# A change to a kernel

A Trainium2 kernel in raw Bass. Each change is traced through the code before it is run; then its result is given, and at the end why.

## The inputs

From the reference program:

~~~python
kernel_name = 'mk_macaron_d1_jaxref_r4_932f1e'
_drawn_inputs = setup_inputs
def setup_inputs(seed: int=0):
    np.random.seed(seed)
    _w = jnp.asarray
    def _L0_attn_setup():
        import jax, jax.numpy as jnp
        from jax import lax
        import numpy as np
        INPUT_DIM, STATE_DIM, CONV_K, EXPAND = (256, 16, 4, 2)
        INNER = INPUT_DIM * EXPAND
        BATCH, SEQ = (2, 512)
        key = jax.random.key(seed)
        ks = jax.random.split(key, 6)
        x = jax.random.normal(ks[0], (BATCH, SEQ, INPUT_DIM), jnp.float32)
        W_in = jax.random.normal(ks[1], (2 * INNER, INPUT_DIM), jnp.float32) * 0.02
        conv_w = jax.random.normal(ks[2], (INNER, 1, CONV_K), jnp.float32) * 0.1
        conv_b = jnp.zeros((INNER,), jnp.float32)
        A_log = jax.random.normal(ks[3], (INNER, STATE_DIM), jnp.float32)
        D = jnp.ones((INNER,), jnp.float32)
        W_out = jax.random.normal(ks[4], (INPUT_DIM, INNER), jnp.float32) * 0.02
        return {'x': x, 'W_in': W_in, 'conv_w': conv_w, 'conv_b': conv_b, 'A_log': A_log, 'D': D, 'W_out': W_out}
    _L0_attn_in = _L0_attn_setup()
    def _L0_ffn_setup():
        import jax, jax.numpy as jnp
        import numpy as np
        SINKHORN_ITERS = 8
        TEMPERATURE = 1.0
        EPS = 1e-06
        def sinkhorn(t):
            t = jnp.log(jnp.clip(t, EPS)) / TEMPERATURE
            for _ in range(SINKHORN_ITERS):
                t = t - jax.nn.logsumexp(t, axis=-2, keepdims=True)
                t = t - jax.nn.logsumexp(t, axis=-1, keepdims=True)
            return jnp.exp(t)
        key = jax.random.key(seed)
        k1, k2, k3 = jax.random.split(key, 3)
        B, N, D, E = (4, 1024, 256, 8)
        x = jax.random.normal(k1, (B, N, D), dtype=jnp.float32)
        gate_w = jax.random.normal(k2, (D, E), dtype=jnp.float32) * D ** (-0.5)
        experts = jax.random.normal(k3, (E, D, D), dtype=jnp.float32) * D ** (-0.5)
        return {'x': x, 'gate_w': gate_w, 'experts': experts}
    _L0_ffn_in = _L0_ffn_setup()
    _d = {'L0_attn_x': _L0_attn_in['x'], 'L0_attn_W_in': _L0_attn_in['W_in'], 'L0_attn_conv_w': _L0_attn_in['conv_w'], 'L0_attn_conv_b': _L0_attn_in['conv_b'], 'L0_attn_A_log': _L0_attn_in['A_log'], 'L0_attn_D': _L0_attn_in['D'], 'L0_attn_W_out': _L0_attn_in['W_out'], 'L0_ffn_gate_w': _L0_ffn_in['gate_w'], 'L0_ffn_experts': _L0_ffn_in['experts']}
    _x0 = _d['L0_attn_x']
    _d['L0_attn_x'] = jax.random.normal(jax.random.fold_in(jax.random.key(seed), 1), (8, 2048, 256), dtype=_x0.dtype)
    del _x0
    return _d
def setup_inputs(seed=0):
    import zlib
    import numpy as np
    out = dict(_drawn_inputs(seed))
    spreads = {'L0_attn_conv_b': (0.0, 0.1), 'L0_attn_D': (1.0, 0.592)}
    factors = {'L0_attn_A_log': 7.58}
    for name, (base, spread) in spreads.items():
        noise = np.random.default_rng([zlib.crc32(name.encode()), seed]).standard_normal(out[name].shape)
        drawn = base * np.exp(spread * noise) if base else spread * noise
        out[name] = jnp.asarray(drawn.astype(out[name].dtype))
    for name, factor in factors.items():
        out[name] = (out[name] * factor).astype(out[name].dtype)
    return out
~~~

## The kernel

This version passes the check below. Parts that the changes do not touch are left out, as marked.

~~~python
from contextlib import ExitStack
import numpy as np
import concourse.bass as bass
from concourse import mybir
ALU = mybir.AluOpType
ACT = mybir.ActivationFunctionType
F32 = mybir.dt.float32
BF16 = mybir.dt.bfloat16
I32 = mybir.dt.int32
U32 = mybir.dt.uint32
AX = mybir.AxisListType
P = 128
NB = 8
NT = 2048
D = 256
KD = D // P
T = NT // P
E = 8
M = NT // E
NH = M // P
SL = E * NH
R = NB * E
YR = E * (M + 1)
ITERS = 8
INNER = 512
J = INNER // P
N = 16
KC = 4
CH = 512
C = NT // CH
# ... lines 31 to 34 left out
def count(value):
    return max(value, 0) if isinstance(value, int) else value
def constants(nc, g, w, ctx):
    def sb(name, shape, dt=F32):
        return ctx.enter_context(nc.sbuf_tensor(name, shape, dt))
    g.ident = sb("ident", [P, P])
# ... lines 41 to 50 left out
    g.skip = sb("skip", [P, J])
# ... lines 52 to 55 left out
    g.passed_dve, g.passed_pool, g.passed_sp = (
        ctx.enter_context(nc.semaphore(n)) for n in ("passed_dve", "passed_pool", "passed_sp"))
# ... lines 58 to 102 left out
def route(nc, g, x, tag):
    x_in = x.rearrange("b (p t) d -> b p t d", t=T)
    xn_out = g.normed.rearrange("(b p t) d -> b p t d", p=P, t=T)
    with ExitStack() as ctx:
        def sb(name, shape, dt=F32):
            return ctx.enter_context(nc.sbuf_tensor(f"{name}_{tag}", shape, dt))
        def sem(name):
            return ctx.enter_context(nc.semaphore(f"{name}_{tag}"))
# ... lines 111 to 117 left out
def logits_stage(nc, g, x_in, xn_out, probs, tag, ctx):
    def sb(name, shape, dt=F32):
        return ctx.enter_context(nc.sbuf_tensor(f"{name}_{tag}", shape, dt))
    def sem(name):
        return ctx.enter_context(nc.semaphore(f"{name}_{tag}"))
# ... lines 123 to 131 left out
    ps_turn = [ctx.enter_context(nc.psum_tensor(f"ps_turn{u}_{tag}", [P, CH], F32)) for u in range(2)]
    ps_logit = [ctx.enter_context(nc.psum_tensor(f"ps_logit{u}_{tag}", [P, CH], F32)) for u in range(2)]
# ... lines 134 to 141 left out
    normed, turns_done, turned_copied, logits_done, probs_done = (
        sem(n) for n in ("normed", "turns_done", "turned_copied", "logits_done", "probs_done"))
# ... lines 144 to 208 left out
    def _(pe):
        def transpose(b, u, t):
            pe.wait_ge(normed, b * T + t + 1)
            if t >= 2:
                pe.wait_ge(turned_copied, count(b * T + t - 1))
            for k in range(KD):
                mm = nc.tensor.transpose(ps_turn[t % 2][:, k * P:(k + 1) * P],
                                         rows_[u][:, t, k * P:(k + 1) * P], g.ident[:])
            mm.then_inc(turns_done, 1)
        def logit(b, u, t):
# ... lines 219 to 221 left out
            for k in range(KD):
                mm = nc.tensor.matmul(ps_logit[u][:, t * E:(t + 1) * E], turned[t % 2][:, k, :],
# ... lines 224 to 234 left out
def sinkhorn_stage(nc, g, probs, tag, outer, ctx):
    def sb(name, shape, dt=F32, c=ctx):
        return c.enter_context(nc.sbuf_tensor(f"{name}_{tag}", shape, dt))
    def sem(name):
        return ctx.enter_context(nc.semaphore(f"{name}_{tag}"))
# ... lines 240 to 245 left out
    ps_sum = ctx.enter_context(nc.psum_tensor(f"ps_sum_{tag}", [P, CH], F32))
    ps_rows = [ctx.enter_context(nc.psum_tensor(f"ps_rows{i}_{tag}", [P, CH], F32)) for i in range(4)]
# ... lines 248 to 280 left out
    def _(pe):
        for i in range(ITERS):
# ... lines 283 to 285 left out
            for t in range(T):
                mm = nc.tensor.matmul(ps_sum[:, 0:R], g.ones[:], weighted[:, t, :],
# ... lines 288 to 294 left out
def top_stage(nc, g, rows, tag, ctx):
    def sb(name, shape, dt=F32):
        return ctx.enter_context(nc.sbuf_tensor(f"{name}_{tag}", shape, dt))
    def sem(name):
        return ctx.enter_context(nc.semaphore(f"{name}_{tag}"))
# ... lines 300 to 322 left out
    def _(dve):
# ... lines 324 to 355 left out
        for q in range(R * NH):
            if q >= NU:
                dve.wait_ge(part_used, count(q - NU + 1))
            nc.vector.tensor_scalar(at_part[q % NU][:], g.iota_col[:], part_f[:, q:q + 1],
                                    g.rank_of[:, q % NH:q % NH + 1], ALU.is_equal, ALU.mult
                                    ).then_inc(part_built, 1)
        dve.wait_ge(part_used, R * NH)
        ranks = ps_rank[:].rearrange("p (r t) -> p r t", t=T)
        step(nc.vector.scalar_tensor_tensor(key[:], ranks, float(E),
                                            g.expert_of[:].unsqueeze(2).to_broadcast([P, R, T]),
                                            ALU.mult, ALU.add))
        step(nc.vector.scalar_tensor_tensor(key[:], ranks, 0.0, key[:], ALU.is_gt, ALU.mult))
        step(nc.vector.tensor_reduce(won[:], key[:].rearrange("p (b e) t -> p b t e", e=E), AX.X, ALU.max))
        nc.vector.tensor_copy(g.token_row[:], won[:])
    @block.scalar
    def _(act):
        act.wait_ge(moved, 2)
        nc.scalar.mul(g.slot_gate[:].rearrange("p b (e h) -> p (b e) h", h=NH),
                      ps_v[:, 0:R * NH].rearrange("p (h r) -> p r h", h=NH), 0.5).then_inc(gate_copied, 1)
    @block.tensor
    def _(pe):
        pe.wait_ge(idx_conv, 1)
        for src, dst in ((idx_f, ps_t), (vals, ps_v)):
            for h in range(NH):
                mm = nc.tensor.transpose(dst[:, h * R:(h + 1) * R], src[:, h * P:(h + 1) * P],
                                         g.ident[0:R, 0:R])
            mm.then_inc(moved, 1)
        for q in range(R * NH):
            row = q // NH
            pe.wait_ge(part_built, q + 1)
            nc.tensor.matmul(ps_rank[:, row * T:(row + 1) * T], at_part[q % NU][:], at_tile[:, q, :],
                             start=(q % NH == 0), stop=(q % NH == NH - 1)).then_inc(part_used, 1)
def mixer(nc, g, x, ctx):
    def sb(name, shape, dt=F32):
        return ctx.enter_context(nc.sbuf_tensor(name, shape, dt))
    def sem(name):
        return ctx.enter_context(nc.semaphore(name))
    def ps(name):
# ... lines 394 to 404 stand in the diff
    xc = [sb(f"xc{i}", [P, NT]) for i in range(J)]
    res = [sb(f"res{i}", [P, NT]) for i in range(2)]
    delta = [sb(f"delta{i}", [P, NT]) for i in range(2)]
    drive = [sb(f"drive{i}", [P, NT]) for i in range(2)]
    x1 = sb("x1", [P, T, D])
    x1t = sb("x1t", [P, KD, NT])
    resid = [sb(f"resid{i}", [P, 2, D]) for i in range(NRES)]
    picked = [sb(f"picked{i}", [P, D]) for i in range(NX)]
    picked_t = [sb(f"picked_t{i}", [P, KD, P]) for i in range(2)]
    routed = [sb(f"routed{i}", [P, D]) for i in range(NY)]
    back = [sb(f"back{i}", [P, D]) for i in range(NK)]
    expert = [sb(f"expert{i}", [P, KD, D]) for i in range(2)]
    slot_now = sb("slot_now", [P, SL], I32)
    gate_now = sb("gate_now", [P, SL])
    row_now = sb("row_now", [P, T], I32)
    stats = sb("m_stats", [P, T, 6])
    moments = sb("m_moments", [P, T, 2])
    rstd = sb("m_rstd", [P, T])
    shift = sb("m_shift", [P, T])
# ... lines 424 to 430 stand in the diff
    setup = sem("m_setup")
    ssm_done, ssm_copied, conv_step, conv_done = (sem(n) for n in ("ssm_done", "ssm_copied", "conv_step", "conv_done"))
    res_done, res_copied, res_gated, xc_done, soft_step, soft_done, drive_done, delta_done = (
        sem(n) for n in ("res_done", "res_copied", "res_gated", "xc_done", "soft_step", "soft_done", "drive_done", "delta_done"))
    gated, y_done, out_done, out_added = (sem(n) for n in ("gated", "y_done", "out_done", "out_added"))
    now_set = sem("now_set")
    picked_in = [sem(f"picked_in{i}") for i in range(NX)]
    pick_turned, pick_copied, expert_done, routed_scaled = (
        sem(n) for n in ("pick_turned", "pick_copied", "expert_done", "routed_scaled"))
    expert_in = [sem(f"expert_in{i}") for i in range(2)]
    routed_out = [sem(f"routed_out{i}") for i in range(NY)]
    back_in = [sem(f"back_in{i}") for i in range(NK)]
    x_in, x1_added = sem("m_x_in"), sem("x1_added")
    x1_stored = [sem(f"x1_stored{i}") for i in range(2)]
    stats_done, moments_done, log_done, rstd_done, shift_done, normed, x1_turned, x1t_copied = (
        sem(n) for n in ("m_stats_done", "m_moments_done", "m_log_var_done", "m_rstd_done", "m_shift_done",
                         "m_normed", "x1_turned", "x1t_copied"))
    resid_in = [sem(f"resid_in{i}") for i in range(NRES)]
    x2_out = [sem(f"x2_out{i}") for i in range(NRES)]
    x_v = x.rearrange("b (p t) d -> b p t d", t=T)
    x1_v = g.x1.rearrange("(b p t) d -> b p t d", p=P, t=T)
    x2_v = g.x2.rearrange("b (p t) d -> b p t d", t=T)
# ... lines 453 to 465 stand in the diff
            body(b, False, False)
        body(NB - 1, False, True)
    block = ctx.enter_context(nc.Block())
    @block.sync
    def _(sp):
        def load_expert(nb, e):
            sp.wait_ge(expert_done, count(nb * SL + (e - 2) * NH + NH if e >= 2 else nb * SL))
            sp.dma_start(expert[e % 2][:], g.experts[e].rearrange("(k p) f -> p k f", p=P)
                         ).then_inc(expert_in[e % 2], 16)
        def load_x(nb):
            sp.dma_start(x1[:], x_v[bass.ds(nb, 1)].rearrange("a p t d -> p (a t) d")).then_inc(x_in, 16)
        def side(nb, first):
            for i in range(NK):
                sp.wait_ge(back_in[i], nb * 16 * (T // NK))
                sp.sem_inc(g.passed_sp, 1)
            for s in range(SL):
                e, h = s // NH, s % NH
                sp.wait_ge(routed_scaled, nb * SL + s + 1)
                sp.dma_start(routed_v[e, 1 + h * P:1 + (h + 1) * P, :],
                             routed[s % NY][:]).then_inc(routed_out[s % NY], 16)
# ... lines 486 to 493 stand in the diff
                sp.wait_ge(x1_added, nb * T + (i + 1) * TH)
                sp.dma_start(x1_v[bass.ds(nb, 1), :, i * TH:(i + 1) * TH, :].rearrange("a p t d -> p (a t) d"),
                             x1[:, i * TH:(i + 1) * TH, :]).then_inc(x1_stored[i], 16)
        def load_resid(b, r):
            sp.dma_start(resid[r % NRES][:], x1_v[bass.ds(b, 1), :, 2 * r:2 * r + 2, :].rearrange("a p t d -> p (a t) d")
                         ).then_inc(resid_in[r % NRES], 16)
        def load_resids(b):
            for i in range(2):
                sp.wait_ge(x1_stored[i], (b + 1) * 16)
                sp.sem_inc(g.passed_sp, 1)
            for r in range(NRES):
                sp.wait_ge(x2_out[r], b * 16 * (G2 // NRES))
                load_resid(b, r)
        def store_results(b):
            for r in range(G2):
                sp.wait_ge(out_added, b * G2 + r + 1)
                sp.dma_start(x2_v[bass.ds(b, 1), :, 2 * r:2 * r + 2, :].rearrange("a p t d -> p (a t) d"), resid[r % NRES][:]
                             ).then_inc(x2_out[r % NRES], 16)
                if r >= 1 and r + NRES - 1 < G2:
                    sp.wait_ge(x2_out[(r - 1) % NRES], (b * (G2 // NRES) + (r - 1) // NRES + 1) * 16)
                    load_resid(b, r + NRES - 1)
        def body(b, first, last):
            if not last:
                load_expert(b + 1, 0)
                load_expert(b + 1, 1)
            if not first:
                store_results(b - 1)
            if not last:
                side(b + 1, False)
            load_resids(b)
        load_x(0)
        load_expert(0, 0)
        load_expert(0, 1)
        side(0, True)
        batches(sp, body)
        store_results(NB - 1)
        for r in range(NRES):
            sp.wait_ge(x2_out[r], NB * 16 * (G2 // NRES))
    @block.gpsimd
    def _(pool):
        def pick(nb, s):
            if s == 0:
                pool.wait_ge(now_set, (nb + 1) * 3)
            pool.wait_ge(pick_turned, nb * SL + (s - NX + 1 if s >= NX else 0))
            pool.sem_inc(g.passed_pool, 1)
            nc.gpsimd.indirect_dma_start(
                out=picked[s % NX][:], out_offset=None, in_=g.normed,
                in_offset=bass.IndirectOffsetOnAxis(ap=slot_now[:, s:s + 1].bitcast(U32), axis=0)
            ).then_inc(picked_in[s % NX], 16)
        def bring_back(nb, t):
            if t == 0:
                for i in range(NY):
                    pool.wait_ge(routed_out[i], (nb + 1) * 16 * (SL // NY))
            pool.wait_ge(x1_added, nb * T + (t - NK + 1 if t >= NK else 0))
            pool.sem_inc(g.passed_pool, 1)
            nc.gpsimd.indirect_dma_start(
                out=back[t % NK][:], out_offset=None, in_=g.routed[0],
                in_offset=bass.IndirectOffsetOnAxis(ap=row_now[:, t:t + 1].bitcast(U32), axis=0)
            ).then_inc(back_in[t % NK], 16)
        def body(b, first, last):
            if not last:
                for s in range(NX):
                    pick(b + 1, s)
            for q in range(1, J * N, 2):
                pool.wait_ge(state_ready, b * J * N + q + 1)
                nc.gpsimd.tensor_tensor(state[q % NS][:], state[q % NS - 1][:], state[q % NS][:], ALU.add
                                        ).then_inc(pair_added, 1)
                if last:
                    continue
                for v in (q, q + 1):
                    if NX <= v - 1 < SL:
                        pick(b + 1, v - 1)
                    if BACK <= v < BACK + T:
# ... lines 567 to 573 left out
    def _(dve):
        def set_now(nb):
            for i in range(NK):
                dve.wait_ge(back_in[i], nb * 16 * (T // NK))
            nc.vector.tensor_copy(slot_now[:], g.slot_token[:, bass.ds(nb, 1), :].rearrange("p a s -> p (a s)")).then_inc(now_set, 1)
# ... lines 579 to 581 left out
        def add_routed(nb, t):
# ... lines 583 to 585 left out
            nc.vector.tensor_tensor(x1[:, t, :], x1[:, t, :], back[t % NK][:], ALU.add).then_inc(x1_added, 1)
            dve.wait_ge(x1_added, nb * T + t + 1)
            nc.vector.bn_stats(stats[:, t, :], x1[:, t, :]).then_inc(stats_done, 1)
        def aggregate(nb):
            dve.wait_ge(stats_done, (nb + 1) * T)
            dve.sem_inc(g.passed_dve, 1)
# ... lines 592 to 598 left out
        def normalise(nb, t):
            if t == 0:
                dve.wait_ge(shift_done, nb + 1)
            if t % TH == 0:
                dve.wait_ge(x1_stored[t // TH], (nb + 1) * 16)
            nc.vector.tensor_scalar(x1[:, t, :], x1[:, t, :], rstd[:, t:t + 1], shift[:, t:t + 1],
                                    ALU.mult, ALU.add).then_inc(normed, 1)
        def conv(b, j, taps):
            u = b * J + j
            v = delta[j % 2]
            for i in taps:
                k = KC - 1 - i
                if i == 0:
                    dve.wait_ge(ssm_copied, (u + 1) * C)
                    ins = nc.vector.tensor_scalar(v[:], conv_in[:, k:k + NT], g.conv_w[:, j, k:k + 1], None, ALU.mult)
                else:
                    dve.wait_ge(conv_step, u * (KC - 1) + i)
                    ins = nc.vector.scalar_tensor_tensor(v[:], conv_in[:, k:k + NT], g.conv_w[:, j, k:k + 1], v[:],
                                                         ALU.mult, ALU.add)
                ins.then_inc(conv_step if i < KC - 1 else conv_done, 1)
        def step_size(b, j):
            u = b * J + j
            dve.wait_ge(soft_done, u + 1)
            nc.vector.scalar_tensor_tensor(delta[j % 2][:], xc_now[j], 0.0, delta[j % 2][:], ALU.max, ALU.add
                                           ).then_inc(delta_done, 1)
        def combine(b, j):
            u = b * J + j
            dve.wait_ge(pair_used, b * (J * N // 2) + (j + 1) * (N // 2))
            dve.wait_ge(res_gated, u + 1)
            for c in range(C):
                s = slice(c * CH, (c + 1) * CH)
                nc.vector.tensor_tensor(res[j % 2][:, s], ps_sum[c][:], res[j % 2][:, s], ALU.mult).then_inc(gated, 1)
# ... lines 631 to 648 stand in the diff
            for j in range(J):
                for n in range(N):
                    q = j * N + n
                    if n == 0:
                        dve.wait_ge(drive_done, b * J + j + 1)
# ... lines 654 to 663 stand in the diff
                            conv(nb, nj, (n - conv_at(j),))
                        if n == silu_at(j) + 1:
                            step_size(nb, nj)
                    if last:
                        continue
                    if ADD <= q < ADD + T:
                        add_routed(b + 1, q - ADD)
# ... lines 671 to 680 left out
        for t in range(T):
            add_routed(0, t)
        aggregate(0)
        scales(0)
        for t in range(T):
            normalise(0, t)
        dve.wait_ge(setup, 2)
# ... lines 688 to 719 stand in the diff
            if c == 0:
                act.wait_ge(conv_done, u)
            nc.scalar.copy(conv_in[:, KC - 1 + c * CH:KC - 1 + (c + 1) * CH], ps_proj[c % 2][:]).then_inc(ssm_copied, 1)
        def copy_res(b, j, c):
            u = b * J + j
            act.wait_ge(res_done, u * C + c + 1)
            if c == 0:
                act.wait_ge(y_done, count(u - 1))
            nc.scalar.copy(res[j % 2][:, c * CH:(c + 1) * CH], ps_proj[c % 2][:]).then_inc(res_copied, 1)
        def gate_res(b, j):
            u = b * J + j
            act.wait_ge(res_copied, (u + 1) * C)
            nc.scalar.activation(res[j % 2][:], res[j % 2][:], ACT.Silu).then_inc(res_gated, 1)
# ... lines 733 to 742 stand in the diff
            act.wait_ge(xc_done, u + 1)
            nc.scalar.activation(delta[j % 2][:], xc_now[j], ACT.Abs).then_inc(soft_step, 1)
            nc.scalar.activation(drive[j % 2][:], xc_now[j], ACT.Square).then_inc(drive_done, 1)
        def soft_exp(b, j):
            u = b * J + j
            act.wait_ge(soft_step, 2 * u + 1)
            nc.scalar.activation(delta[j % 2][:], delta[j % 2][:], ACT.Exp, scale=-1.0).then_inc(soft_step, 1)
# ... lines 750 to 755 left out
        def body(b, first, last):
            for j in range(J):
                for n in range(N):
                    q = j * N + n
                    if n == 0:
                        act.wait_ge(delta_done, b * J + j + 1)
                    before = q - NS if q >= NS else max(v for v in range(J * N) if v % NS == q) - J * N
# ... lines 763 to 772 stand in the diff
                        copy_res(b, j, n - 2 - C)
                    if RES <= q < RES + C:
                        copy_res(b, J - 1, q - RES)
# ... lines 776 to 783 stand in the diff
                        gate_res(b, j)
                    if not (last and j == J - 1):
                        nb, nj = (b, j + 1) if j < J - 1 else (b + 1, 0)
                        if n == silu_at(j):
                            activate(nb, nj)
                        if n == silu_at(j) + 1:
                            magnitude(nb, nj)
                            soft_exp(nb, nj)
                        if n == silu_at(j) + 2:
# ... lines 793 to 806 stand in the diff
        both_tables()
        magnitude(0, 0)
        soft_exp(0, 0)
        soft_log(0, 0)
# ... lines 811 to 847 stand in the diff
                mm = nc.tensor.matmul(ps_proj[bank][:], g.w_in[:, k, col:col + P], x1t[:, k, c * CH:(c + 1) * CH],
                                      start=(k == 0), stop=(k == KD - 1))
            return mm
# ... lines 851 to 857 stand in the diff
                pe.wait_ge(ssm_copied, u * C)
            else:
                pe.wait_ge(res_copied, count((u - 1) * C if j else u * C))
            project(c % 2, j * P, c).then_inc(ssm_done, 1)
        def project_res(b, j, c):
            u = b * J + j
            if c >= 2:
                pe.wait_ge(res_copied, count(u * C + c - 1))
            elif j < J - 1:
                pe.wait_ge(ssm_copied, (u + 2) * C)
            else:
# ... lines 869 to 891 stand in the diff
                project_res(b, j, n - 2 - C)
# ... lines 893 to 900 stand in the diff
            for v in range(LEAD):
                beside(b, v, last)
            for j in range(J):
                for n in range(1, N, 2):
                    q = j * N + n
                    for c in range(C):
                        if c == 0:
                            pe.wait_ge(pair_added, b * (J * N // 2) + q // 2 + 1)
                        if n == 1:
                            pe.wait_ge(gated, count((b * J + j - 1) * C + c + 1))
# ... lines 911 to 927 stand in the diff
        for r in range(G2):
            project_out(NB - 1, r, True)
def ffn(nc, g, x, out, ctx):
    def sb(name, shape, dt=F32):
        return ctx.enter_context(nc.sbuf_tensor(name, shape, dt))
    def sem(name):
        return ctx.enter_context(nc.semaphore(name))
    def ps(name):
        return ctx.enter_context(nc.psum_tensor(name, [P, CH], F32))
    NX = NY = NK = 4
    expert = sb("f_expert", [P, E, KD, D])
    slot_now = [sb(f"f_slot_now{i}", [P, SL], I32) for i in range(2)]
    row_now = sb("f_row_now", [P, T], I32)
    picked = [sb(f"f_picked{i}", [P, D]) for i in range(NX)]
    picked_t = [sb(f"f_picked_t{i}", [P, KD, P]) for i in range(2)]
    routed = [sb(f"f_routed{i}", [P, D]) for i in range(NY)]
    back = [sb(f"f_back{i}", [P, D]) for i in range(NK)]
    total = sb("f_total", [P, T, D])
    ps_turn = [ps(f"f_ps_turn{i}") for i in range(2)]
    ps_out = [ps(f"f_ps_out{i}") for i in range(2)]
    expert_in, now_set, rows_set = sem("f_expert_in"), sem("f_now_set"), sem("f_rows_set")
    picked_in = [sem(f"f_picked_in{i}") for i in range(NX)]
    routed_out = [sem(f"f_routed_out{i}") for i in range(NY)]
    back_in = [sem(f"f_back_in{i}") for i in range(NK)]
# ... lines 952 to 955 left out
    routed_v = [table.rearrange("(m e) d -> e m d", e=E) for table in g.routed]
# ... lines 957 to 1040 left out
    def _(act):
        def slots(b):
            for s in range(SL):
                act.wait_ge(product, b * SL + s + 1)
                act.wait_ge(routed_out[s % NY], (b * (SL // NY) + s // NY) * 16)
                nc.scalar.activation(routed[s % NY][:], ps_out[s % 2][:, 0:D], ACT.Identity,
                                     scale=g.slot_gate[:, bass.ds(b, 1), s:s + 1].rearrange("p a s -> p (a s)")).then_inc(scaled, 1)
# ... lines 1048 to 1051 left out
    def _(pe):
        def turn(b, s):
            pe.wait_ge(picked_in[s % NX], (b * (SL // NX) + s // NX + 1) * 16)
            pe.wait_ge(copied, count(b * SL + s - 1 if s >= 2 else b * SL))
            for k in range(KD):
                mm = nc.tensor.transpose(ps_turn[s % 2][:, k * P:(k + 1) * P], picked[s % NX][:, k * P:(k + 1) * P], g.ident[:])
            mm.then_inc(turned, 1)
        def apply_expert(b, s):
            pe.wait_ge(copied, b * SL + s + 1)
            pe.wait_ge(scaled, count(b * SL + s - 1 if s >= 2 else b * SL))
            for k in range(KD):
                mm = nc.tensor.matmul(ps_out[s % 2][:, 0:D], picked_t[s % 2][:, k, :], expert[:, s // NH, k, :],
                                      start=(k == 0), stop=(k == KD - 1))
            mm.then_inc(product, 1)
# ... lines 1066 to 1084 left out
def kernel(L0_attn_x, L0_attn_W_in, L0_attn_conv_w, L0_attn_conv_b, L0_attn_A_log, L0_attn_D, L0_attn_W_out,
# ... lines 1086 to 1090 left out
    def given(name, a):
        a = np.ascontiguousarray(a)
        arrays[name] = a
        return nc.dram_tensor(name, a.shape, mybir.dt.from_np(a.dtype), kind="ExternalInput").ap()
# ... lines 1095 to 1105 left out
    g.normed = nc.dram_tensor("normed_rows", (NB * NT, D), F32).ap()
    g.routed = [nc.dram_tensor(f"routed_rows{i}", (YR, D), F32).ap() for i in range(2)]
    g.x1 = nc.dram_tensor("x1_rows", (NB * NT, D), F32).ap()
    g.x2 = nc.dram_tensor("x2_rows", (NB, NT, D), F32).ap()
# ... lines 1110 to 1112 left out
~~~

## The check

Each version is built for the chip and then run in the instruction-level simulator with its race detector on. The run must end, and the outputs must be finite and agree with the reference within bounds. A version can fail by a data race, a semaphore race, a deadlock, NaN or inf, wrong values, a read of memory that it has not written, or a refusal by the build. The simulator fills memory that was never written with NaN and refuses most reads of bytes that still belong to an earlier tile. The race detector takes semaphore waits and drains, with what follows from them, as order. Queue order serves between TensorE's matmuls and transposes, except in the row-tile case below; on another engine it does not order a compute instruction's write after an earlier compute instruction's read, whatever the distance. It also counts as data races, when nothing orders them, two engines on one PSUM bank and 32-partition quadrant, reads included; two matmuls from different row tiles of one tiling mode into one bank and quadrant; and two Pool instructions in which different Q7 cores both read or both write the same 16 partitions, the cores being counted from each operand's start partition. A wait on an engine's compute instruction covers its earlier compute instructions. Most reads of SBUF or PSUM bytes last written under another tensor's name are refused, padding included.

## Change 1, to the kernel above

~~~diff
--- before.py
+++ after.py
@@ -394,11 +394,12 @@
         return ctx.enter_context(nc.psum_tensor(name, [P, CH], F32))
     NS, NX, NY, NK, NRES = 6, 3, 2, 4, 4
     LEAD = NS
-    FFN = 9
-    BACK = 24
+    FFN = 6
+    BACK = 21
     ADD = BACK + NK
     SCALES = ADD + T + 1
     TURN = SCALES + 5
+    OUT = 5
     RES = 43
     state = [sb(f"state{i}", [P, NT]) for i in range(NS)]
     conv_in = sb("conv_in", [P, KC - 1 + NT])
@@ -424,7 +425,7 @@
     eps = sb("m_eps", [P, 1])
     ps_sum = [ps(f"ps_states{c}") for c in range(C)]
     ps_proj = [ps(f"ps_proj{i}") for i in range(2)]
-    ps_misc = [ps(f"ps_misc{i}") for i in range(2)]
+    ps_rows = [ps(f"ps_rows{i}") for i in range(2)]
     decay_ready = sem("decay_ready")
     state_ready = sem("state_ready")
     pair_added, pair_used = sem("pair_added"), sem("pair_used")
@@ -453,13 +454,13 @@
     routed_v = g.routed[0].rearrange("(m e) d -> e m d", e=E)
     G2 = T // 2
     TH = T // 2
-    xc_now = [x1[:, TH:T, :].rearrange("p t d -> p (t d)")] + [xc[j][:] for j in range(1, J)]
+    x1_half = [x1[:, i * TH:(i + 1) * TH, :].rearrange("p t d -> p (t d)") for i in range(2)]
+    xc_now = [x1_half[1], xc[3][:], xc[2][:], xc[3][:]]
+    y_now = [xc[0][:], xc[1][:], xc[2][:], x1_half[0]]
     def silu_at(j):
-        return (12, 10, 10, 13)[j]
+        return 11 if j == J - 1 else 10
     def conv_at(j):
         return TURN - (J - 1) * N + 6 if j == J - 1 else 4
-    def out_at(n):
-        return [r for r, at in enumerate((5, 6, 6, 7, 7, 8, 9, 9)) if at == n]
     def batches(eng, body):
         body(0, True, False)
         with eng.Fori(1, NB - 1) as b:
@@ -486,8 +487,9 @@
                 if h == NH - 1 and e + 2 < E:
                     load_expert(nb, e + 2)
                 if s == 12 and not first:
-                    sp.wait_ge(x1_turned, nb * T)
+                    sp.wait_ge(x1_turned, nb * G2)
                     sp.wait_ge(y_done, (nb - 1) * J + 1)
+                    sp.wait_ge(out_done, (nb - 1) * G2)
                     sp.sem_inc(g.passed_sp, 1)
                     load_x(nb)
             for i in range(2):
@@ -631,18 +633,18 @@
             dve.wait_ge(gated, (u + 1) * C)
             if j == 0:
                 dve.wait_ge(out_done, b * G2)
-            nc.vector.scalar_tensor_tensor(xc[j][:], res[j % 2][:], g.skip[:, j:j + 1], xc_now[j], ALU.add, ALU.mult
+            nc.vector.scalar_tensor_tensor(y_now[j], res[j % 2][:], g.skip[:, j:j + 1], xc_now[j], ALU.add, ALU.mult
                                            ).then_inc(y_done, 1)
         def add_out(b, r):
             dve.wait_ge(out_done, b * G2 + r + 1)
             dve.wait_ge(resid_in[r % NRES], (b * (G2 // NRES) + r // NRES + 1) * 16)
-            nc.vector.tensor_tensor(resid[r % NRES][:].rearrange("p t d -> p (t d)"), ps_misc[r % 2][:],
+            nc.vector.tensor_tensor(resid[r % NRES][:].rearrange("p t d -> p (t d)"), ps_rows[1][:],
                                     resid[r % NRES][:].rearrange("p t d -> p (t d)"), ALU.add).then_inc(out_added, 1)
-        def finish(b, n):
-            if n == 2:
+        def finish(b, q):
+            if q == 2:
                 combine(b, J - 1)
-            for r in out_at(n):
-                add_out(b, r)
+            if q in range(OUT, OUT + T, 2):
+                add_out(b, (q - OUT) // 2)
         def body(b, first, last):
             if not last:
                 set_now(b + 1)
@@ -654,10 +656,10 @@
                     dve.wait_ge(decay_ready, b * J * N + q + 1)
                     nc.vector.tensor_tensor_scan(state[q % NS][:], state[q % NS][:], drive[j % 2][:], 0.0,
                                                  ALU.mult, ALU.add).then_inc(state_ready, 1)
+                    if not first:
+                        finish(b - 1, q)
                     if j and n == 2:
                         combine(b, j - 1)
-                    if not first and j == 0:
-                        finish(b - 1, n)
                     if not (last and j == J - 1):
                         nb, nj = (b, j + 1) if j < J - 1 else (b + 1, 0)
                         if conv_at(j) <= n < conv_at(j) + KC:
@@ -688,32 +690,32 @@
         conv(0, 0, range(KC))
         step_size(0, 0)
         batches(dve, body)
-        for n in range(N):
-            finish(NB - 1, n)
+        for q in range(OUT + T):
+            finish(NB - 1, q)
     @block.scalar
     def _(act):
-        def copy_pick(nb, s):
-            act.wait_ge(pick_turned, nb * SL + s + 1)
-            act.wait_ge(expert_done, count(nb * SL + s - 1 if s >= 2 else nb * SL))
-            nc.scalar.copy(picked_t[s % 2][:].rearrange("p k n -> p (k n)"), ps_misc[0][:, 0:KD * P]
-                           ).then_inc(pick_copied, 1)
-        def scale_routed(nb, s):
-            act.wait_ge(expert_done, nb * SL + s + 1)
-            if s == 0:
+        def read_bank(nb, s):
+            act.wait_ge(pick_turned, nb * SL + min(s + 1, SL))
+            act.wait_ge(expert_done, nb * SL + s)
+            if s < SL:
+                nc.scalar.copy(picked_t[s % 2][:].rearrange("p k n -> p (k n)"), ps_rows[0][:, 0:KD * P]
+                               ).then_inc(pick_copied, 1)
+            if s == 1:
                 act.wait_ge(now_set, (nb + 1) * 3)
-            act.wait_ge(routed_out[s % NY], (nb * (SL // NY) + s // NY) * 16)
-            nc.scalar.activation(routed[s % NY][:], ps_misc[1][:, 0:D], ACT.Identity, scale=gate_now[:, s:s + 1]
-                                 ).then_inc(routed_scaled, 1)
+            if s:
+                act.wait_ge(routed_out[(s - 1) % NY], (nb * (SL // NY) + (s - 1) // NY) * 16)
+                nc.scalar.activation(routed[(s - 1) % NY][:], ps_rows[0][:, CH - D:CH], ACT.Identity,
+                                     scale=gate_now[:, s - 1:s]).then_inc(routed_scaled, 1)
         def deviation(nb):
             act.wait_ge(moments_done, (nb + 1) * T)
             act.wait_ge(normed, nb * T)
             nc.scalar.activation(rstd[:], moments[:, :, 1], ACT.Ln, bias=eps[:, 0:1]).then_inc(log_done, 1)
             act.wait_ge(log_done, nb + 1)
             nc.scalar.activation(rstd[:], rstd[:], ACT.Exp, scale=-0.5).then_inc(rstd_done, 1)
-        def copy_turned(nb, t):
-            act.wait_ge(x1_turned, nb * T + t + 1)
-            nc.scalar.copy(x1t[:].rearrange("p k (n t) -> p k n t", t=T)[:, :, :, t],
-                           ps_misc[t % 2][:, 0:KD * P].rearrange("p (k n) -> p k n", k=KD)).then_inc(x1t_copied, 1)
+        def copy_turned(nb, i):
+            act.wait_ge(x1_turned, nb * G2 + i + 1)
+            nc.scalar.copy(x1t[:].rearrange("p k (n t) -> p t k n", t=T)[:, 2 * i:2 * i + 2],
+                           ps_rows[i % 2][:].rearrange("p (t k n) -> p t k n", t=2, k=KD)).then_inc(x1t_copied, 1)
         def copy_ssm(b, j, c):
             u = b * J + j
             act.wait_ge(ssm_done, u * C + c + 1)
@@ -733,10 +735,14 @@
         def activate(b, j):
             u = b * J + j
             act.wait_ge(conv_done, u + 1)
-            if j:
+            if j == 1:
+                act.wait_ge(y_done, b * J)
+            elif j == 2:
                 act.wait_ge(out_done, b * G2)
+            elif j == 3:
+                act.wait_ge(y_done, b * J + 2)
             else:
-                act.wait_ge(x1_turned, (b + 1) * T)
+                act.wait_ge(x1_turned, (b + 1) * G2)
             nc.scalar.activation(xc_now[j], delta[j % 2][:], ACT.Silu, bias=g.conv_b[:, j:j + 1]).then_inc(xc_done, 1)
         def magnitude(b, j):
             u = b * J + j
@@ -763,10 +769,8 @@
                     act.wait_ge(pair_used if q % 2 else pair_added, count(b * (J * N // 2) + before // 2 + 1))
                     nc.scalar.activation(state[q % NS][:], delta[j % 2][:], ACT.Exp, scale=g.neg_a[:, j, n:n + 1]
                                          ).then_inc(decay_ready, 1)
-                    if not last and FFN <= q < FFN + SL:
-                        copy_pick(b + 1, q - FFN)
-                    if not last and FFN < q <= FFN + SL:
-                        scale_routed(b + 1, q - FFN - 1)
+                    if not last and FFN <= q <= FFN + SL:
+                        read_bank(b + 1, q - FFN)
                     if j < J - 1 and 2 <= n < 2 + C:
                         copy_ssm(b, j + 1, n - 2)
                     if j < J - 1 and 2 + C <= n < 2 + 2 * C:
@@ -776,8 +780,8 @@
                     if not last and q == SCALES + 1:
                         deviation(b + 1)
                     if not last and TURN <= q < TURN + 4:
-                        for t in range(4 * (q - TURN), 4 * (q - TURN) + 4):
-                            copy_turned(b + 1, t)
+                        for i in range(2 * (q - TURN), 2 * (q - TURN) + 2):
+                            copy_turned(b + 1, i)
                     if not last and TURN + 4 <= q < TURN + 4 + C:
                         copy_ssm(b + 1, 0, q - TURN - 4)
                     if n == silu_at(j):
@@ -793,14 +797,13 @@
                             soft_log(nb, nj)
                     if n == silu_at(j):
                         both_tables()
-        for s in range(SL):
-            copy_pick(0, s)
-            scale_routed(0, s)
+        for s in range(SL + 1):
+            read_bank(0, s)
         act.wait_ge(setup, 2)
         both_tables()
         deviation(0)
-        for t in range(T):
-            copy_turned(0, t)
+        for i in range(G2):
+            copy_turned(0, i)
         for c in range(C):
             copy_ssm(0, 0, c)
         activate(0, 0)
@@ -811,37 +814,37 @@
         batches(act, body)
     @block.tensor
     def _(pe):
-        def turn_pick(nb, s):
-            full = [len([v for v in range(SL) if v % NX == i]) for i in range(NX)]
-            pe.wait_ge(picked_in[s % NX], (nb * full[s % NX] + s // NX + 1) * 16)
+        def fill_bank(nb, s):
             if s:
                 pe.wait_ge(pick_copied, nb * SL + s)
+                pe.wait_ge(routed_scaled, nb * SL + s - 1)
             else:
-                pe.wait_ge(x1t_copied, nb * T)
+                pe.wait_ge(x1t_copied, nb * G2)
+            if s:
+                e = (s - 1) // NH
+                pe.wait_ge(expert_in[e % 2], (nb * (E // 2) + e // 2 + 1) * 16)
+                for k in range(KD):
+                    mm = nc.tensor.matmul(ps_rows[0][:, CH - D:CH], picked_t[(s - 1) % 2][:, k, :], expert[e % 2][:, k, :],
+                                          start=(k == 0), stop=(k == KD - 1))
+                mm.then_inc(expert_done, 1)
+            if s < SL:
+                full = [len([v for v in range(SL) if v % NX == i]) for i in range(NX)]
+                pe.wait_ge(picked_in[s % NX], (nb * full[s % NX] + s // NX + 1) * 16)
+                for k in range(KD):
+                    mm = nc.tensor.transpose(ps_rows[0][:, k * P:(k + 1) * P], picked[s % NX][:, k * P:(k + 1) * P], g.ident[:])
+                mm.then_inc(pick_turned, 1)
+        def turn_x1(nb, i):
+            pe.wait_ge(normed, nb * T + 2 * i + 2)
+            if i >= 2:
+                pe.wait_ge(x1t_copied, count(nb * G2 + i - 1))
+            elif i == 0:
+                pe.wait_ge(routed_scaled, (nb + 1) * SL)
+            else:
                 pe.wait_ge(out_added, count((nb - 1) * G2))
-            for k in range(KD):
-                mm = nc.tensor.transpose(ps_misc[0][:, k * P:(k + 1) * P], picked[s % NX][:, k * P:(k + 1) * P], g.ident[:])
-            mm.then_inc(pick_turned, 1)
-        def apply_expert(nb, s):
-            e = s // NH
-            pe.wait_ge(pick_copied, nb * SL + s + 1)
-            pe.wait_ge(expert_in[e % 2], (nb * (E // 2) + e // 2 + 1) * 16)
-            if s:
-                pe.wait_ge(routed_scaled, nb * SL + s)
-            for k in range(KD):
-                mm = nc.tensor.matmul(ps_misc[1][:, 0:D], picked_t[s % 2][:, k, :], expert[e % 2][:, k, :],
-                                      start=(k == 0), stop=(k == KD - 1))
-            mm.then_inc(expert_done, 1)
-        def turn_x1(nb, t):
-            pe.wait_ge(normed, nb * T + t + 1)
-            if t >= 2:
-                pe.wait_ge(x1t_copied, count(nb * T + t - 1))
-            elif t == 0:
-                pe.wait_ge(pick_copied, (nb + 1) * SL)
-            else:
-                pe.wait_ge(routed_scaled, (nb + 1) * SL)
-            for k in range(KD):
-                mm = nc.tensor.transpose(ps_misc[t % 2][:, k * P:(k + 1) * P], x1[:, t, k * P:(k + 1) * P], g.ident[:])
+            for t in (2 * i, 2 * i + 1):
+                for k in range(KD):
+                    c = (t % 2) * KD + k
+                    mm = nc.tensor.transpose(ps_rows[i % 2][:, c * P:(c + 1) * P], x1[:, t, k * P:(k + 1) * P], g.ident[:])
             mm.then_inc(x1_turned, 1)
         def project(bank, col, c):
             for k in range(KD):
@@ -851,7 +854,7 @@
         def project_ssm(b, j, c):
             u = b * J + j
             if c == 0:
-                pe.wait_ge(x1t_copied, (b + 1) * T)
+                pe.wait_ge(x1t_copied, (b + 1) * G2)
             if c >= 2:
                 pe.wait_ge(ssm_copied, count(u * C + c - 1))
             elif j == 1:
@@ -869,23 +872,21 @@
                 pe.wait_ge(res_copied, u * C)
             project(c % 2, INNER + j * P, c).then_inc(res_done, 1)
         def project_out(b, r, last):
-            if r >= 2:
-                pe.wait_ge(out_added, b * G2 + r - 1)
-            elif r == 0:
+            if r:
+                pe.wait_ge(out_added, b * G2 + r)
+            else:
                 pe.wait_ge(y_done, (b + 1) * J)
-                pe.wait_ge(x1t_copied, NB * T if last else (b + 2) * T)
+                pe.wait_ge(x1t_copied, NB * G2 if last else (b + 2) * G2)
             for t in (2 * r, 2 * r + 1):
                 for j in range(J):
-                    mm = nc.tensor.matmul(ps_misc[r % 2][:, (t % 2) * D:(t % 2 + 1) * D],
-                                          xc[j][:].rearrange("p (n t) -> p n t", t=T)[:, :, t],
+                    mm = nc.tensor.matmul(ps_rows[1][:, (t % 2) * D:(t % 2 + 1) * D],
+                                          y_now[j].rearrange("p (n t) -> p n t", t=T)[:, :, t],
                                           g.w_out[:, j, :], start=(j == 0), stop=(j == J - 1))
             mm.then_inc(out_done, 1)
         def beside(b, v, last):
             j, n = v // N, v % N
-            if not last and FFN <= v < FFN + SL:
-                turn_pick(b + 1, v - FFN)
-            if not last and FFN < v <= FFN + SL:
-                apply_expert(b + 1, v - FFN - 1)
+            if not last and FFN <= v <= FFN + SL:
+                fill_bank(b + 1, v - FFN)
             if j < J - 1 and 2 <= n < 2 + C:
                 project_ssm(b, j + 1, n - 2)
             if j < J - 1 and 2 + C <= n < 2 + 2 * C:
@@ -893,8 +894,8 @@
             if RES <= v < RES + C:
                 project_res(b, J - 1, v - RES)
             if not last and TURN <= v < TURN + 4:
-                for t in range(4 * (v - TURN), 4 * (v - TURN) + 4):
-                    turn_x1(b + 1, t)
+                for i in range(2 * (v - TURN), 2 * (v - TURN) + 2):
+                    turn_x1(b + 1, i)
             if not last and TURN + 4 <= v < TURN + 4 + C:
                 project_ssm(b + 1, 0, v - TURN - 4)
         def body(b, first, last):
@@ -911,17 +912,15 @@
                         mm = nc.tensor.matmul(ps_sum[c][:], g.ident[:], state[q % NS][:, c * CH:(c + 1) * CH],
                                               start=(n == 1), stop=(n == N - 1))
                     mm.then_inc(pair_used, 1)
-                    if not first and q < 4:
-                        for r in range(G2 // 4 * (q - 1), G2 // 4 * (q - 1) + G2 // 2):
-                            project_out(b - 1, r, False)
                     for v in (q + LEAD - 1, q + LEAD):
                         if v < J * N:
                             beside(b, v, last)
-        for s in range(SL):
-            turn_pick(0, s)
-            apply_expert(0, s)
-        for t in range(T):
-            turn_x1(0, t)
+                    if not first and q < T:
+                        project_out(b - 1, q // 2, False)
+        for s in range(SL + 1):
+            fill_bank(0, s)
+        for i in range(G2):
+            turn_x1(0, i)
         for c in range(C):
             project_ssm(0, 0, c)
         batches(pe, body)
~~~

### Trace

1. Hunks in order.
- FFN goes 9→6 and BACK 24→21, so with T=16, NK=4: ADD=25, SCALES=42, TURN=47. OUT=5 is new.
- `ps_misc` becomes `ps_rows` (two 2 KiB banks).
- `xc_now` becomes x1 half 1, xc[3], xc[2], xc[3]. `y_now` becomes xc[0], xc[1], xc[2], x1 half 0. `silu_at` changes and `out_at` goes.
- SP: `load_x` waits on x1_turned in units of G2=8, and gains an out_done wait.
- DVE: `combine` writes y_now. `add_out` reads only `ps_rows[1]`. `finish` runs by q, with add_out(r) at q=5+2r.
- ACT: `read_bank` merges the pick copy and the scale from bank 0. `copy_turned` takes two t at a time. `activate` gets new waits.
- PE: `fill_bank` merges expert product and transpose in bank 0. `turn_x1` fills a whole bank. `project_out` uses bank 1 alone, one r per odd q, issued after `beside`.

2. Sizes. M=256, NH=2, SL=16, C=4, J*N=64. The line `NS, NX, NY, NK, NRES = 6, 3, 2, 4, 4` gives NY=2. SBUF allocations do not grow.

3. Could the product matmul's `start` damage transposes in bank 0? Products use columns 256:512 and transposes 0:256. The Trainium skill's PSUM page says `first_mm` clears written bits, not data. Transpose results are also already copied: `pick_copied >= nb*SL+s` precedes the product. The scale of product s-2 is covered by `routed_scaled >= nb*SL+s-1`. ACT reads only after pick_turned s+1 and expert_done s. At s=16 the `min(s+1, SL)` caps the turn count at 16. Bank 0 is ordered at both ends.

4. Is picked_t reused early? read_bank(s) writes slot s%2, last read by product s-2. It waits `expert_done >= nb*SL+s`, which includes products 0..s-1. The reuse is safe.

5. Is xc[3] overwritten while needed? activate(b,1) waits y_done 4b, so combine(b-1,3) has read it. activate(b,3) waits y_done 4b+2, so combine(b,1) has read it. activate(b,2) writes xc[2] after out_done 8b, past the projections of b-1. These waits close the aliases.

6. Is x1 half 0 free for combine(b,3) in body b+1? Batch b+1 was turned before activate(b+1,0), which waits `x1_turned >= (b+2)*G2`. DVE follows that through soft_done and drive_done before q=2. The next `load_x(nb)` waits `out_done >= (nb-1)*G2`, past the last projection that reads this half. Ordered.

7. Bank 1: turn_x1(i=1) waits for all adds of the previous output. project_out(r=0) waits x1t_copied (b+2)*8 with its b one behind, thus every turn through the current batch. For r>0, `out_added >= b*G2+r` frees the single bank. No overlap of engines appears.

8. What moved in PE order? At odd q, PE issues the pair matmul, then `beside` for v=q+5 and q+6, then project_out(b-1, q//2). At q=1: fill_bank 0 and 1, then r=0. At q=3: fill_bank 2 and 3, then r=1. At q=5: v=10 is fill_bank(4), v=11 is fill_bank(5), then r=2. At q=15, r=7. Formerly all eight r were issued by q=3, ahead of the beside calls at that q.

9. Does the pick path alone progress? fill_bank(1) at PE q=1 needs read_bank(0) at ACT q=6. Its exponential needs pair_added for pair (0,1), so DVE scan 1 only. fill_bank(3) needs read_bank(2) at ACT q=8, whose exponential needs pair (2,3). The scans are available. DVE add_out(0) at q=5 gets project_out(0) from PE q=1. On these waits alone the schedule advances.

10. A remaining wait in read_bank is routed_out. Take body 1, the first with `first` false, b=1 and nb=2. read_bank(2,3) at ACT q=9 scales index 2 into routed[0] and waits `routed_out[0] >= (2*8 + 1)*16 = 272`. Batches 0 and 1 give 2*8*16=256. The missing 16 must come from the store of slot 0 in SP's side(2).

11. Can SP reach that store? Its body is `load_expert(b + 1, 0)`, `load_expert(b + 1, 1)`, then `if not first: store_results(b - 1)`, and only then `side(b + 1, False)`. store_results(0) loops r=0..7 with `sp.wait_ge(out_added, b * G2 + r + 1)`, so side(2) needs out_added=8. add_out(0,7) runs at DVE q=19 and needs project_out(0,7), issued at PE q=15.

12. Where is PE meanwhile? At q=5, fill_bank(2,4) waits pick_copied 2*16+4=36, which read_bank(3)'s copy can give because it precedes the routed_out wait. It then waits `routed_scaled >= nb*SL + s - 1 = 35`. Scales 0 and 1 bring it to 34. The 35th is scale index 2, held in step 10. The matching project_out(0,2) stands after it in PE's queue.

13. The cycle: ACT waits routed_out[0] 272 ← SP side(2) slot 0 ← SP store_results(0) at r=2, wanting out_added 3 ← DVE add_out(0,2) at q=9, wanting out_done 3 ← PE project_out(0,2) ← PE fill_bank(2,4), wanting routed_scaled 35 ← ACT. Only projections 0 and 1 precede the blocked PE instruction.

14. Does another increment break it? The printed producer of routed_out is SP's routed store, of routed_scaled is read_bank, of out_added is add_out, and of out_done is project_out. Other engines hold no alternative route. Body 0 escapes because store_results is skipped. The old order closed this hazard: adds ended at DVE q=9, their projections preceded the beside work of PE q=3, and the first scale needing a new store was index 2 at ACT q=12.

15. Remaining places: conv stays at TURN+6 relative to the turns (q=53), with ssm copies at 51..54, so conv's wait can be met by ACT q=54. combine(b,0) at q=18 waits out_done 8b from PE q=15, which would be fine without the cycle. `ps_rows[i % 2][:]` viewed as t, k, n has 2*2*128=512 elements, matching the destination.

16. Weighing: the aliases and bank orders hold by explicit waits. The four-engine cycle in body 1 depends on fixed queue orders and semaphore counts, not timing, so it is expected on every schedule. The forecast is a run that stops in the second batch.

Verdict before the run: it deadlocks (chance of passing: 3 in 100).

### Result

The version deadlocked.

~~~text
DeadlockException: Deadlock detected!
simulate(): machine quiescent with 6 timeline(s) still parked — deadlock:
  Core 0: SP waits for DVE, DVE waits for PE, PE waits for ACT, ACT waits for SP.
  The program has branches, so an instruction said to be still to come may never run.
  Core 0: SP is stuck at I-13015 (FusedRegOps, just before kernel.py:512): out_added (Sem162) is 2 and must be >= 3. DVE I-4040 (TensorTensor, kernel.py:641) adds 1 on each pass of its loop, and DVE is stuck in that loop at I-4079; 23 more instructions would add to it.
  Core 0: DVE is stuck at I-4079 (EventSemaphore, just before kernel.py:641): out_done (Sem161) is 2 and must be >= 3. PE I-6927 (Matmult, kernel.py:882) adds 1 on each pass of its loop, and PE is stuck in that loop at I-6997; 23 more instructions would add to it.
  Core 0: PE is stuck at I-6997 (EventSemaphore, just before kernel.py:827): routed_scaled (Sem170) is 34 and must be >= 35. ACT I-5418 (Activation, kernel.py:707) adds 1 on each pass of its loop, and ACT is stuck in that loop at I-5450; 15 more instructions would add to it.
  Core 0: ACT is stuck at I-5450 (Activation, kernel.py:707): routed_out0 (Sem173) is 256 and must be >= 272. SP I-2516 (DMACopy, kernel.py:485) would add 16, but comes 25 instructions after I-13015, where SP is stuck; 7 more instructions would add to it.
  ... the rest is left out
~~~

## Trying a fix

Step 13 found it: out_added 2 against 3, out_done 2 against 3, routed_scaled 34 against 35 and routed_out0 256 against 272 are its four links. SP must alternate routed stores with result stores; moving `project_out` alone leaves `add_out` spread to q=19, beyond the blocked ACT step.

~~~diff
--- before.py
+++ after.py
@@ -476,5 +476,5 @@
         def load_x(nb):
             sp.dma_start(x1[:], x_v[bass.ds(nb, 1)].rearrange("a p t d -> p (a t) d")).then_inc(x_in, 16)
-        def side(nb, first):
+        def side(nb, first, prev=None):
             for i in range(NK):
                 sp.wait_ge(back_in[i], nb * 16 * (T // NK))
@@ -485,4 +485,6 @@
                 sp.dma_start(routed_v[e, 1 + h * P:1 + (h + 1) * P, :],
                              routed[s % NY][:]).then_inc(routed_out[s % NY], 16)
+                if h == 0 and prev is not None:
+                    store_results(prev, (e,))
                 if h == NH - 1 and e + 2 < E:
                     load_expert(nb, e + 2)
@@ -507,6 +509,6 @@
                 sp.wait_ge(x2_out[r], b * 16 * (G2 // NRES))
                 load_resid(b, r)
-        def store_results(b):
-            for r in range(G2):
+        def store_results(b, rs=range(G2)):
+            for r in rs:
                 sp.wait_ge(out_added, b * G2 + r + 1)
                 sp.dma_start(x2_v[bass.ds(b, 1), :, 2 * r:2 * r + 2, :].rearrange("a p t d -> p (a t) d"), resid[r % NRES][:]
@@ -519,8 +521,8 @@
                 load_expert(b + 1, 0)
                 load_expert(b + 1, 1)
-            if not first:
+            if last:
                 store_results(b - 1)
-            if not last:
-                side(b + 1, False)
+            else:
+                side(b + 1, False, None if first else b - 1)
             load_resids(b)
         load_x(0)
~~~

Result r now follows routed slot 2r. Its projection needs scale 2r-1, hence only slot 2r-3, already stored. Result r-3, which reloads resid for add r, also comes early enough. `load_x` after slot 12 needs projection 7, hence slot 11. All eight results still precede `load_resids`. No buffer or semaphore is added. The remaining risk is a race or wrong value beyond the old stopping point, so a pass is likely but not certain. Chance of passing: 80 in 100.

The patched version passed the check.

The run confirms that the ring is gone and that the patched version ends with accepted outputs; it was not run on a chip. The patch cures the fault and keeps every line of the change's new schedule outside SP's queue. It gives up some freedom there: result r now waits behind the store of slot 2r. The last body keeps the full `store_results(b - 1)` loop, harmless because no routed store follows it there.

## Why change 1 failed

The deciding rule comes from the code and the message: each engine meets its waits in program order, and every needed increment lies behind another's wait. SP's full result loop ahead of the routed stores also stood in the passing kernel, so alternating the stores is one cure and not, as the try's "must" has it, the only one. There `if not first and q < 4:` put the projections, and `out_at` the adds, early enough for the loop to drain without new slot stores. No timing enters, so a chip would hang too (not run).

The trace in hindsight. The forecast before the first run was right, and steps 10 to 13 decided it and hold. The result settles step 14: no other increment breaks the ring. The deadlocked run did not test the alias and bank orders of steps 3 to 7 beyond its stop. The patched version, which leaves those lines as they were, ran past that point and passed, so the check found no second fault behind the ring.

To carry over. When a change spreads one engine's work among other waits on its queue, walk every other engine's queue that drains that work. Check that no increment which the part now issued later itself needs, directly or through other engines, stands there behind a wait for that part; here the increment was that of a buffer-freeing store.
